# A change to a kernel

A Trainium2 kernel in raw Bass. Each change is traced through the code before it is run; then its result is given, and at the end why.

## The inputs

From the reference program:

~~~python
kernel_name = 'mk_seq_postln_d1_jaxref_r8_14a54f'
~~~

The reference program's inputs, by name, type and shape:

~~~text
L0_attn_hidden_states: float32 [2, 512, 512]
L0_attn_Wq: float32 [512, 4096]
L0_attn_Wk: float32 [512, 1024]
L0_attn_Wv: float32 [512, 1024]
L0_attn_Wo: float32 [4096, 512]
L0_ffn_W_base: float32 [512, 512]
L0_ffn_b_base: float32 [512]
L0_ffn_W_router: float32 [8, 512]
L0_ffn_b_router: float32 [8]
L0_ffn_lora_A: float32 [8, 512, 16]
L0_ffn_lora_B: float32 [8, 16, 512]
~~~

## The kernel

This version passes the check below. Parts that the changes do not touch are left out, as marked.

~~~python
import numpy as np
import concourse.bass as bass
from concourse import mybir
from contextlib import ExitStack
G, B, NI, HG, C = 8, 2, 4, 4, 4
NU, NT = G * B, G * B * NI
SCALE = 128.0 ** -0.5
EPS = 1e-5
NV = 16
TWO15 = 32768.0
DOWN = 2.0 ** -24
BIG = 3.0e38
def v_tile(u, i):
    p, r = divmod(u, 4)
    if u == 0:
        return 0, 4 + i
    if i not in (1, 2):
        return None
    if r == 0:
        return p, 5 + i
    return (p + 1, 2 * r - 3 + i) if p < 3 else None
def v_slot(p, tt):
    return (8 * p + tt) % NV
def new_values(n):
    return [(n + 1) // 2] if n % 2 and (n + 1) // 2 < G // 2 else []
def fetches(u, i):
    g, b = divmod(u, B)
    n = g + 2
    if b and n < G:
        if i == 1:
            return [("wq", n, h) for h in range(HG)] + [("wk", n)] + [("wo", n, h) for h in range(HG)] + [("wv", p, k) for p in new_values(n) for k in range(2)]
    if u == 0 and i == 0:
        return [("wo", 1, h) for h in range(HG)] + [("wv", p, k) for p in new_values(1) for k in range(2)]
    if u == NU - 2:
        return {0: [("lb",), ("wra",)], 1: [("wb", c) for c in range(C)]}.get(i, [])
    return []
def splits(u, i):
    g, b = divmod(u, B)
    n = g + 1
    if n < G:
        if b:
            return {0: [("wo", n, 2), ("wo", n, 3)]}.get(i, [])
        more = [("wv", p, k) for p in new_values(n) for k in range(2)]
        return {1: [("wq", n, 0), ("wk", n)], 2: [("wq", n, h) for h in (1, 2, 3)],
                3: more + [("wo", n, 0), ("wo", n, 1)]}.get(i, [])
    if u == NU - 2:
        return {0: [("lb",)], 1: [("wra",)], 2: [("wb", 0), ("wb", 1)], 3: [("wb", 2), ("wb", 3)]}[i]
    return []
def projections(u, i):
    steps = {0: [("Q", u + 1, 1), ("Q", u + 1, 2)][u == 0:], 1: [("Q", u + 1, 3)], 2: [("Q", u + 2, 0)], 3: [("K", u + 2)]}[i]
    return [x for x in steps if x[1] < NU]
WORK = {"PV": 3, "W": 3, "Q": 12, "K": 12, "Vp": 6, "F": 3}
def shares(others, n):
    total = sum(WORK.get(x[0], 0) for x in others)
    runs, at = [[] for _ in range(n)], 0
    for x in others:
        w = WORK.get(x[0], 0)
        runs[min(n - 1, int(n * (at + w / 2) / total))].append(x)
        at += w
    return runs
def ahead(t, runs):
    for h in range(HG):
        yield ("S", t, h)
# ... lines 64 to 76 left out
def with_maxima(t, runs):
    u, i = divmod(t, NI)
    g, b = divmod(u, B)
    n = 1 if u == 0 else g + 2
    if u == 0 and i == 0:
        runs[3] += [("most", "o", 1), ("most", "v", 1)]
    elif b and n < G and i == 2:
        runs[1] += [("most", "q", n)]
        runs[3] += [("most", "k", n)] + [("most", "v", p) for p in new_values(n)]
    elif b and n < G and i == 3:
        runs[2] += [("most", "o", n)]
    return runs
def reads(name, key):
    if name == "S":
        return [("K_lo", key[0] // NI), ("Q_lo", key[0] // NI, key[1])]
    if name == "PV":
        u = key[0] // NI
        return [("Vp_lo", u // B // 2, 4 * (u % B) + key[1])]
    return [("O_lo", key[0])] if name == "W" else []
# ... lines 96 to 99 left out
        yield from (x for x in held if x in needed)
# ... lines 101 to 105 left out
        elif name in ("K", "Q", "Vp"):
# ... lines 107 to 112 left out
def plan():
    for piece in (("wk", 0), ("x", 0, 0), ("x", 0, 1), ("x", 0, 2), ("x", 0, 3), ("wq", 0, 0), ("wq", 0, 1), ("wq", 0, 2),
                  ("wq", 0, 3), ("x", 1, 0), ("x", 1, 1), ("x", 1, 2), ("x", 1, 3), ("wv", 0, 0), ("wv", 0, 1), ("wo", 0, 0),
                  ("wo", 0, 1), ("wo", 0, 2), ("wo", 0, 3)):
        yield ("fetch", *piece)
    yield ("consts",)
    yield ("rows",)
    yield ("most", "k", 0)
    yield ("most", "x0", 0)
    yield ("most", "x0", 1)
    yield ("most", "x0", 2)
    yield ("warm",)
    yield ("turn", "A")
    yield ("factor", "A")
    yield ("most", "q", 0)
    yield ("turn", "B")
    yield ("wk", 0)
    yield ("x", 0, 0)
    yield ("factor", "B")
# ... lines 132 to 135 left out
    yield ("wq", 0, 1)
    yield ("K", 0)
    yield ("wq", 0, 2)
    yield ("most", "x1", 0)
    yield ("Q", 0, 0)
    yield ("most", "v", 0)
    yield ("wq", 0, 3)
    yield ("Q", 0, 1)
    yield ("turn", "C")
    yield ("S", 0, 0)
    yield ("S", 0, 1)
    yield ("factor", "C")
# ... lines 148 to 168 left out
    yield ("norm", 0, 1)
    yield ("Q", 1, 0)
    yield ("rest", 0, 1)
    yield ("turn", "D")
    for h in range(HG):
        yield ("fetch", "wq", 1, h)
    yield ("fetch", "wk", 1)
    runs = shares([("Vp", 0, 2), ("factor", "D"), ("wo", 0, 0), ("K", 1), ("wo", 0, 1), ("Q", 1, 1), ("wo", 0, 2), ("Vp", 0, 3),
                   ("wo", 0, 3)], 6)
# ... lines 178 to 180 left out
    for t in range(NT):
        u, i = divmod(t, NI)
        g, b = divmod(u, B)
        late = u == NU - 1
        fill = [("W", t - 1, h) for h in range(HG)] if t else []
        fill[0 if i == 1 else len(fill):0 if i == 1 else len(fill)] = projections(u, i)
        if b == 0 and g + 1 < G and i == (g == 0):
            fill[2:2] = [("turn", g + 1)]
            fill[6:6] = [("factor", g + 1)]
        if v_tile(u, i):
            fill += [("Vp", *v_tile(u, i))]
        if u and (i != 1 or u == NU - 2):
            fill[3:3] = splits(u, i)
        pv = [("PV", t, j) for j in range(i + 1)]
        for piece in fetches(u, i):
# ... lines 196 to 274 left out
    yield ("st2", 7)
    yield ("fin", 7)
PIECES = ("wk", "x", "wq", "wv", "wo", "wra", "wb", "lb")
NSC = 6 + 4 * (G - 1)
def column(kind, n):
    if kind == "x":
        return 3 * n
    if n == 0:
        return {"k": 1, "q": 2, "v": 4, "o": 5}[kind]
    return 6 + 4 * (2 * n - 2) + 3 if kind == "v" else 6 + 4 * (n - 1) + "qko".index(kind)
def stage_groups(stage):
    if stage in ("A", "B", "C", "D"):
        return {"A": [("x", 0, 3), ("k", 0, 1)], "B": [("q", 0, 1)], "C": [("x", 1, 1), ("v", 0, 1)], "D": [("o", 0, 1)]}[stage]
    return [(kind, stage, 1) for kind in "qko"] + [("v", p, 1) for p in new_values(stage)]
def maximum_column(kind, n, m=0):
    if kind == "x0":
        return NSC + m
    return column("x", 1) if kind == "x1" else column(kind, n)
def on_dve(name, key):
    if name == "wk":
        return key == (0,)
    if name == "x":
        return key[0] == 0 or key[1] % 2 == 1
    if name == "wq":
        return key in ((0, 0), (0, 2))
    if name == "wv":
        return key == (0, 1)
    return name == "wo" and key[0] == 0 and key[1] % 2 == 0
def on_act_queue(piece):
    return piece in (("x", 0, 1), ("x", 0, 3), ("wq", 0, 1), ("wq", 0, 3))
def raw_slot(name, *key):
    if name == "x":
        return 11 + 4 * key[0] + key[1]
    return {"wq": 0, "wk": 4, "wo": 5, "wv": 9, "lb": 4, "wra": 9, "wb": 0}[name] + (key[-1] if name in ("wq", "wo", "wv", "wb") else 0)
class Seen:
    def __init__(self, engine):
        self.engine, self.most = engine, {}
    def wait_ge(self, sem, n):
        if self.most.get(sem.name, 0) < n:
            self.engine.wait_ge(sem, n)
            self.most[sem.name] = n
def post_ln_block(nc, xT_d, x_d, wq_d, wk_d, wv_d, wo_d, wb_d, wra_d, lb_d, bb_d, br_d, out_d):
    f32, f32r, f16, i32 = mybir.dt.float32, mybir.dt.float32r, mybir.dt.float16, mybir.dt.int32
    ALU, ACT = mybir.AluOpType, mybir.ActivationFunctionType
    ctx = ExitStack()
    with ctx:
        def sb(name, shape, dt=f32):
            return ctx.enter_context(nc.sbuf_tensor(name, shape, dt))
# ... lines 323 to 326 left out
        kT = sb("kT", [128, 2, 2, 512], f16)
        qT = sb("qT", [128, 2, 2, HG, 512], f16)
        v16 = sb("v16", [128, 2, NV, 256], f16)
        rowmax = sb("rowmax", [128, NSC + 3])
        allmax = sb("allmax", [128, NSC])
        bound = sb("bound", [128, NSC])
        power = sb("power", [128, NSC])
        scale_of = sb("scale_of", [128, NSC])
        xpower2 = sb("xpower2", [128, 2])
        xpower = sb("xpower", [128, 2])
        back_of = sb("back_of", [128, G, 4])
        warm = sb("warm", [128, 1])
# ... lines 339 to 342 left out
        y = sb("y", [128, 8, 512])
        mask = sb("mask", [128, 512])
        ident = sb("ident", [128, 128])
        mx = sb("mx", [128, 8])
        rs = sb("rs", [128, 8])
        ri = sb("ri", [128, 2, 8])
        bb = sb("bb", [128, 512])
        br = sb("br", [128, 8])
        ik = sb("ik", [128, 8])
        ones8 = sb("ones8", [128, 8])
        mhalf = sb("mhalf", [128, 1])
# ... lines 354 to 359 left out
        bank = [ctx.enter_context(nc.psum_tensor(f"bank{n}", [128, 512], f32)) for n in range(8)]
# ... lines 361 to 366 left out
        with ExitStack() as early:
            wq = early.enter_context(nc.sbuf_tensor("wq", [128, 2, 2, HG, 512], f16))
            wv = early.enter_context(nc.sbuf_tensor("wv", [128, 2, 1024], f16))
# ... lines 370 to 375 left out
        signals = {
            "K": ["K"], "K_hi": ["kT_hi"], "K_lo": ["kT_lo"], "Q": ["Q"], "Q_hi": ["qT_hi"], "Q_lo": ["qT_lo"],
            "Vp": ["Vp"], "Vp_hi": ["v_hi"], "Vp_lo": ["v_lo"], "O_hi": ["oT_hi"], "O_lo": ["oT_lo"],
            "turn": ["turn"], "factor": ["allmax", "bound", "power", "scales"], "exp": ["exp"], "warm": ["table"],
            "st1": ["st1_bn", "st1_mv", "st1_var", "st1"], "ln1": ["ln1"], "zt": ["zt", "zT_hi", "zT_lo", "zb"],
            "R": ["R"], "base": ["base"],
            "sp": ["ra_half", "ra", "sp0", "sp1", "sp2", "sp3", "sp4", "hw"],
            "ht": ["ht", "hwT_hi", "hwT_lo"],
            "consts": ["mask0", "ident0", "mask", "ident", "mhalf", "ones8", "ik"],
        }
        number, sems, unit = {}, {}, {}
        def count(kind, *key, by=1):
            if kind not in sems:
                sems[kind], number[kind], unit[kind] = ctx.enter_context(nc.semaphore(f"s_{kind}")), {}, by
            number[kind][key] = len(number[kind]) + 1
        def done(kind, *key):
            return sems[kind], number[kind][key] * unit[kind]
        pieces, before, taken = {}, {}, {}
        for name, *key in order:
            if name == "factor":
                if key[0] != "A":
                    count("backs", *key)
                for kind, n, m in stage_groups(*key):
                    if kind == "x":
                        count("xpower", n)
            if name == "fetch":
# ... lines 402 to 409 left out
                    count("scaled", name, *key)
            elif name == "most":
                count("most", *key)
            elif name == "S":
                count("S", *key)
                count("max", *key)
            elif name == "inv":
# ... lines 417 to 453 left out
        def piece_done(name, *key):
            return done("lo_dve" if on_dve(name, key) else "lo_pool", name, *key)
        free = {"S": [(n, None) for n in (0, 1, 2)], "A": [(n, None) for n in (3, 4, 5, 6, 7)]}
        place, freed = {}, {}
        def take(kind, *step):
            place[step], freed[step] = free[kind].pop(0)
        def give(kind, step, *event):
            free[kind].append((place[step], event))
        for step in order:
# ... lines 463 to 473 left out
            elif name == "turn":
                take("S", *step)
            elif name == "factor":
                give("S", ("turn", *key), "allmax", *key)
            elif name == "PV":
                if key[1] == 0:
                    take("A", "PV", key[0])
# ... lines 481 to 517 left out
        def halves(name, key):
            if name == "x":
                return [xT[:, s, key[1], key[0] * 512:(key[0] + 1) * 512] for s in range(2)]
            if name == "wk":
                return [wk[:, key[0] % 2, s, :] for s in range(2)]
            if name == "wq":
                return [wq[:, key[0] % 2, s, key[1], :] for s in range(2)]
            if name == "wv":
                return [wv[:, s, key[1] * 512:(key[1] + 1) * 512] for s in range(2)]
            if name == "wo":
                return [wo[:, key[0] % 2, s, key[1], :] for s in range(2)]
            return wra if name == "wra" else wb[key[0]] if name == "wb" else lb
        def scale_for(name, key):
            if name in ("wra", "wb", "lb"):
                return None
            kind, n = name[-1], key[0]
            stage = {"x": ("A", "C")[n % 2], "k": "A", "q": "B", "v": "C", "o": "D"}[kind]
            if kind != "x" and n:
                stage = 2 * n - 1 if kind == "v" else n
            c = column(kind, n)
            return scale_of[:, c:c + 1], stage
        def raw_of(name, key, blocks=False):
            at = raw_slot(name, *key)
            r = extra[:, at - 11, :] if at > 10 else raw[:, 512 * at:512 * at + (544 if name == "wra" else 512)]
            parts = {"wk": C, "wq": C, "wv": 2, "wra": C}.get(name)
            return r.rearrange("p (c n) -> p c n", c=parts) if parts and blocks else r
        def halves_of_probs(t, h):
            w = 128 * (t % NI + 1)
            both = p16[:, h // 2, 0:4 * w].rearrange("p (s h n) -> p s h n", s=2, h=2)
            return both[:, 0, h % 2, :], both[:, 1, h % 2, :]
        def turned_of(t, j, s):
            w = 128 * (t % NI + 1)
            two = 2 * (t % 2)
            x = pT16[:, two:two + 2, 0:4 * w].rearrange("p a (s h n) -> p a s h n", s=2, h=2)
            return x[:, :, s, :, j * 128:(j + 1) * 128]
        def most_pieces(kind, n):
            if kind == "x0":
                return [("x", 0, c) for c in ((0, 1), (2,), (3,))[n]]
            if kind == "x1":
                return [("x", 1, c) for c in range(C)]
            if kind == "k":
                return [("wk", n)]
            return [("w" + kind, n, h) for h in range(2 if kind == "v" else HG)]
        def most_input(kind, n):
            at, to = (raw_slot(*most_pieces(kind, n)[m]) for m in (0, -1))
            return extra[:, at - 11:to - 10, :].rearrange("p a n -> p (a n)") if at > 10 else raw[:, 512 * at:512 * (to + 1)]
        def score_scale(t):
            u = t // NI
            return back_of[:, u // B, u % B:u % B + 1]
        def scales_back(g, x):
            return done("backs", g if g else "BCD"[x])
        def psum(*step):
            return bank[place[step]]
        block = ctx.enter_context(nc.Block())
        @block.sync
        def _(eng):
            sp_ = Seen(eng)
            for name, *key in order:
                key = tuple(key)
                if name == "fetch":
                    if not on_act_queue(key):
                        for piece in before[key]:
                            sp_.wait_ge(*piece_done(*piece))
                        eng.dma_start(raw_of(key[0], key[1:], True), source(key[0], key[1:])).then_inc(sems[f"raw{pieces[key]}"], 16)
                elif name == "rows":
                    eng.dma_start(bb[:, :], bb_d.rearrange("(a n) -> a n", a=1).to_broadcast([128, 512])).then_inc(sems["bb"], 16)
                    eng.dma_start(br[:, :], br_d.rearrange("(a n) -> a n", a=1).to_broadcast([128, 8])).then_inc(sems["br"], 16)
                    eng.dma_start(y[:, :, :], x_d.rearrange("(k p) n -> p k n", p=128)).then_inc(sems["rows"], 16)
                elif name == "rest":
# ... lines 587 to 595 left out
                    eng.dma_start_transpose(
                        pT16[:, 2 * (t % 2) + q, 0:cols].rearrange("p (c n) -> p c n", n=128),
                        p16[:, q, 0:cols]).then_inc(sems[f"turned{q}"], 16)
                elif name == "fin":
                    k, = key
# ... lines 601 to 604 left out
        def _(eng):
            pool = Seen(eng)
            for name, *key in order:
                key = tuple(key)
                if name == "consts":
                    eng.memset(mask[:, :], 0.0).then_inc(sems["mask0"], 1)
                    eng.memset(ident[:, :], 0.0).then_inc(sems["ident0"], 1)
                    pool.wait_ge(*done("mask0"))
                    eng.affine_select(out=mask[:, 384:512], in_=mask[:, 384:512], compare_op=ALU.is_ge, fill=-BIG,
                                      base=0, pattern=[[-1, 128]], channel_multiplier=1).then_inc(sems["mask"], 1)
                    pool.wait_ge(*done("ident0"))
                    eng.affine_select(out=ident[:, :], in_=ident[:, :], compare_op=ALU.not_equal, fill=1.0,
                                      base=0, pattern=[[-1, 128]], channel_multiplier=1).then_inc(sems["ident"], 1)
                    eng.memset(mhalf[:, :], -0.5).then_inc(sems["mhalf"], 1)
                    eng.memset(ones8[:, :], 1.0).then_inc(sems["ones8"], 1)
                    for m in range(8):
                        made = eng.memset(ik[:, m:m + 1], 1.0 / (m + 1))
                    made.then_inc(sems["ik"], 1)
                elif name in PIECES and not on_dve(name, key):
                    hi, lo = halves(name, key)
                    scale = scale_for(name, key)
                    pool.wait_ge(*done("hi", name, *key))
                    if scale:
                        pool.wait_ge(*done("scales", scale[1]))
                        eng.tensor_scalar(raw_of(name, key), raw_of(name, key), scale[0], None,
                                          ALU.mult).then_inc(sems["scaled"], 1)
                        pool.wait_ge(*done("scaled", name, *key))
                    eng.tensor_tensor(out=lo, in0=raw_of(name, key), in1=hi if scale else hi.bitcast(f32),
                                      op=ALU.subtract).then_inc(sems["lo_pool"], 1)
                elif name == "st1":
                    k, = key
                    n = k % 4
                    pool.wait_ge(*done("st1_mv", k))
                    eng.tensor_scalar(vs[:, n:n + 1], mv[:, n, 1:2], EPS, None, ALU.add).then_inc(sems["st1_var"], 1)
                    pool.wait_ge(*done("st1_var", k))
                    pool.wait_ge(*done("mhalf"))
                    eng.tensor_tensor(out=rstd[:, n:n + 1], in0=vs[:, n:n + 1], in1=mhalf[:, :],
                                      op=ALU.pow).then_inc(sems["st1"], 1)
                elif name == "zt":
                    k, = key
                    pool.wait_ge(*done("bb"))
                    pool.wait_ge(*done("zt", k))
                    eng.tensor_tensor(out=y[:, k, :], in0=y[:, k, :], in1=bb[:, :], op=ALU.add).then_inc(sems["zb"], 1)
                elif name == "st2" or name == "F" and key[0] < 5:
                    k, = key
                    n = k % 4
                    pool.wait_ge(*done("st2_mv", k))
                    eng.tensor_scalar(vs[:, 4 + n:5 + n], mv[:, 4 + n, 1:2], EPS, None, ALU.add).then_inc(sems["st2_var"], 1)
                    pool.wait_ge(*done("st2_var", k))
                    eng.tensor_tensor(out=rstd[:, 4 + n:5 + n], in0=vs[:, 4 + n:5 + n], in1=mhalf[:, :],
                                      op=ALU.pow).then_inc(sems["st2"], 1)
# ... lines 656 to 689 left out
                    eng.activation(warm[:, :], mhalf[:, :], ACT.Exp).then_inc(sems["table"], 1)
# ... lines 691 to 717 left out
                                   accum_out=rs[:, k:k + 1]).then_inc(sems["exp"], 1)
# ... lines 719 to 758 left out
        def _(eng):
            dve = Seen(eng)
            for name, *key in order:
                key = tuple(key)
                if name in PIECES and on_dve(name, key):
                    hi, lo = halves(name, key)
                    scale = scale_for(name, key)
                    dve.wait_ge(*done("scales", scale[1]))
                    dve.wait_ge(*done("hi", name, *key))
                    eng.scalar_tensor_tensor(out=lo, in0=raw_of(name, key), scalar=scale[0], in1=hi, op0=ALU.mult,
                                             op1=ALU.subtract).then_inc(sems["lo_dve"], 1)
                elif name == "K_lo":
                    dve.wait_ge(*done("kT_hi", *key))
                    u, = key
                    eng.scalar_tensor_tensor(out=kT[:, u % 2, 1, :], in0=psum("K", u)[:, :], scalar=DOWN, in1=kT[:, u % 2, 0, :],
                                             op0=ALU.mult, op1=ALU.subtract).then_inc(sems["kT_lo"], 1)
                elif name == "Q_lo":
                    u, h = key
                    dve.wait_ge(*done("qT_hi", u, h))
                    eng.scalar_tensor_tensor(out=qT[:, u % 2, 1, h, :], in0=psum("Q", u, h)[:, :], scalar=DOWN,
                                             in1=qT[:, u % 2, 0, h, :], op0=ALU.mult, op1=ALU.subtract).then_inc(sems["qT_lo"], 1)
                elif name == "Vp_lo":
                    p, tt = key
                    s = v_slot(p, tt)
                    dve.wait_ge(*done("v_hi", p, tt))
                    eng.scalar_tensor_tensor(
                        out=v16[:, 1, s, :], in0=psum("Vp", p, tt)[:, 0:256], scalar=DOWN,
                        in1=v16[:, 0, s, :], op0=ALU.mult, op1=ALU.subtract).then_inc(sems["v_lo"], 1)
                elif name == "most":
                    kind, n = key
                    for piece in most_pieces(kind, n):
                        dve.wait_ge(*done(f"raw{pieces[piece]}", *piece))
                    c = maximum_column(kind, n, n if kind == "x0" else 0)
                    eng.tensor_reduce(out=rowmax[:, c:c + 1], in_=most_input(kind, n), axis=mybir.AxisListType.X, op=ALU.max,
                                      apply_absolute_value=True).then_inc(sems["most"], 1)
                elif name == "factor":
                    stage, = key
                    groups = stage_groups(stage)
                    cols = [column(*x[:2]) for x in groups]
                    c0, c1 = cols[0], cols[-1] + 1
                    dve.wait_ge(*done("turn", stage))
                    if stage == "A":
                        eng.tensor_reduce(out=allmax[:, 0:1], in_=psum("turn", "A")[:, 0:384], axis=mybir.AxisListType.X, op=ALU.max)
                        made = eng.tensor_reduce(out=allmax[:, 1:2], in_=psum("turn", "A")[:, 384:512],
                                                 axis=mybir.AxisListType.X, op=ALU.max)
                    else:
                        made = eng.tensor_reduce(
                            out=allmax[:, c0:c1], in_=psum("turn", stage)[:, 0:128 * (c1 - c0)].rearrange("p (a n) -> p a n", n=128),
                            axis=mybir.AxisListType.X, op=ALU.max)
                    made.then_inc(sems["allmax"], 1)
                    dve.wait_ge(*done("allmax", stage))
                    eng.tensor_scalar(bound[:, c0:c1], allmax[:, c0:c1], 2.0 ** -40, None, ALU.max).then_inc(sems["bound"], 1)
                    dve.wait_ge(*done("bound", stage))
                    eng.tensor_scalar(power[:, c0:c1].bitcast(i32), bound[:, c0:c1].bitcast(i32), 0x7f800000, None,
                                      ALU.bitwise_and).then_inc(sems["power"], 1)
                    dve.wait_ge(*done("power", stage))
                    made = eng.tensor_scalar(scale_of[:, c0:c1].bitcast(i32), power[:, c0:c1].bitcast(i32), -1.0, float(268 << 23),
                                             ALU.mult, ALU.add).then_inc(sems["scales"], 1)
                    for b in range(B):
                        if ("x", b) in [x[:2] for x in groups]:
                            px = power[:, column("x", b):column("x", b) + 1]
                            eng.tensor_scalar(xpower[:, b:b + 1], px, 2.0 ** -18, None, ALU.mult)
                            made = eng.tensor_scalar(xpower2[:, b:b + 1], px, px, -SCALE * 2.0 ** -8, ALU.mult,
                                                     ALU.mult).then_inc(sems["xpower"], 1)
                            dve.wait_ge(*done("xpower", b))
                    n = 0 if stage in ("A", "B", "C", "D") else stage
                    pq, pk, po, pv = (power[:, column(kind, m):column(kind, m) + 1] for kind, m in (
                        ("q", n), ("k", n), ("o", n), ("v", n // 2)))
                    if stage in ("B", "C"):
                        b = "BC".index(stage)
                        made = eng.tensor_scalar(back_of[:, 0, b:b + 1], xpower2[:, b:b + 1], pq, pk, ALU.mult, ALU.mult)
                    elif stage not in ("A", "D"):
                        made = eng.tensor_scalar(back_of[:, n, 0:2], xpower2[:, :], pq, pk, ALU.mult, ALU.mult)
                    if stage not in ("A", "B", "C"):
                        made = eng.tensor_scalar(back_of[:, n, 2:4], xpower[:, :], pv, po, ALU.mult, ALU.mult)
                    if stage != "A":
                        made.then_inc(sems["backs"], 1)
                elif name == "S":
                    t, h = key
                    w = 128 * (t % NI + 1)
                    k = 4 * (t % 2) + h
                    dve.wait_ge(*done("mask"))
                    if t:
                        dve.wait_ge(*done("p_lo", t - 1, h // 2))
                    dve.wait_ge(*scales_back(t // NI // B, t // NI % B))
                    dve.wait_ge(*done("S", t, h))
                    eng.tensor_tensor_reduce(
                        out=pr[:, h, 0:w], in0=psum("S", t, h)[:, 0:w], in1=mask[:, 512 - w:512], scale=score_scale(t), scalar=BIG,
                        op0=ALU.add, op1=ALU.min, accum_out=mx[:, k:k + 1]).then_inc(sems["max"], 1)
                elif name == "inv":
                    t, q = key
                    k = 4 * (t % 2) + 2 * q
                    dve.wait_ge(*done("exp", t, 2 * q + 1))
                    eng.reciprocal(ri[:, 0, k:k + 2], rs[:, k:k + 2]).then_inc(sems["ri0"], 1)
                    dve.wait_ge(*done("ri0", t, q))
                    eng.tensor_scalar(ri[:, 1, k:k + 2], ri[:, 0, k:k + 2], TWO15, None, ALU.mult).then_inc(sems["ri"], 1)
                elif name == "rest":
                    t, q = key
# ... lines 857 to 865 left out
                elif name == "O_lo":
                    t, = key
                    dve.wait_ge(*done("oT_hi", t))
                    eng.scalar_tensor_tensor(
                        out=oT[:, t % 2, 1, :], in0=psum("PV", t)[:, :], scalar=1 / TWO15, in1=oT[:, t % 2, 0, :],
                        op0=ALU.mult, op1=ALU.subtract).then_inc(sems["oT_lo"], 1)
                elif name == "W" and key[1] == HG - 1:
                    t = key[0]
# ... lines 874 to 940 left out
                    eng.tensor_tensor(out=y[:, k, :], in0=psum("base", k)[:, :], in1=y[:, k, :],
                                      op=ALU.add).then_inc(sems["y2"], 1)
# ... lines 943 to 950 left out
        def _(eng):
            pe = Seen(eng)
            half3 = ((0, 0), (0, 1), (1, 0))
            for name, *key in order:
# ... lines 955 to 999 left out
                elif name == "S":
# ... lines 1001 to 1003 left out
                    out = psum("S", t, h)[:, 0:w]
                    pe.wait_ge(*done("kT_lo", u))
                    pe.wait_ge(*done("qT_lo", u, h))
                    for q, k in half3:
                        made = eng.matmul(out, qT[:, u % 2, q, h, i * 128:(i + 1) * 128], kT[:, u % 2, k, 0:w], start=q + k == 0, stop=q == 1)
                    made.then_inc(sems["S"], 1)
                elif name == "PV":
# ... lines 1011 to 1014 left out
                    cols = slice((g % 2) * 128, (g % 2) * 128 + 128)
                    pe.wait_ge(*done("v_lo", g // 2, 4 * b + j))
                    for q in range(2):
                        pe.wait_ge(*done(f"turned{q}", t))
                    out = psum("PV", t)[:, :].rearrange("p (a h n) -> p a h n", a=2, h=2)
                    for a, p in half3:
# ... lines 1021 to 1024 left out
                elif name == "W":
                    t, h = key
                    g = t // NI // B
                    pe.wait_ge(*piece_done("wo", g, h))
                    pe.wait_ge(*done("oT_lo", t))
                    for a, w in half3:
                        made = eng.matmul(psum("W", t)[:, :], oT[:, t % 2, a, h * 128:(h + 1) * 128], wo[:, g % 2, w, h, :],
                                          start=h == 0 and a + w == 0, stop=h == HG - 1 and a == 1)
                    if h == HG - 1:
                        made.then_inc(sems["W"], 1)
                elif name == "turn":
                    stage, = key
                    at = 0
                    for kind, n, m in stage_groups(stage):
                        kind = kind + str(n) if kind == "x" else kind
                        for k in range(m):
                            of = (kind, k if kind == "x0" else 0 if kind == "x1" else n)
                            pe.wait_ge(*done("most", *of))
                            c = maximum_column(*of, k)
                            made = eng.matmul(psum("turn", stage)[:, 128 * at:128 * (at + 1)],
                                              rowmax[:, c:c + 1].to_broadcast([128, 128]), ident[:, :], start=True, stop=True)
                            at += 1
                    made.then_inc(sems["turn"], 1)
                elif name == "zt":
                    k, = key
                    out = psum("zt", k)
                    pe.wait_ge(*done("ln1", k))
                    for c in range(C):
                        made = eng.transpose(out[:, c * 128:(c + 1) * 128], y[:, k, c * 128:(c + 1) * 128], ident[:, :])
                    made.then_inc(sems["zt"], 1)
                elif name == "base":
                    k, c0, c1 = key
                    pe.wait_ge(*done("zT_lo", k))
                    for c in range(c0, c1):
                        pe.wait_ge(*piece_done("wb", c))
                        for z, w in half3:
                            made = eng.matmul(psum("base", k)[:, :], zT[z][:, k % 2, c * 128:(c + 1) * 128], wb[c][w],
                                              start=c == 0 and z + w == 0, stop=False)
                    if c1 == C:
                        made.then_inc(sems["base"], 1)
                elif name == "R":
                    k, = key
                    out = psum("R", k)[:, 0:272].rearrange("p (a n) -> p a n", a=2)
                    pe.wait_ge(*piece_done("wra"))
                    pe.wait_ge(*done("zT_lo", k))
                    for c in range(C):
                        for z in range(2):
# ... lines 1072 to 1074 left out
                elif name == "ht":
                    k, = key
                    pe.wait_ge(*done("hw", k))
                    eng.transpose(psum("ht", k)[:, 0:128], hw[:, k % 2, :], ident[:, :]).then_inc(sems["ht"], 1)
                elif name == "F":
                    k, = key
                    pe.wait_ge(*piece_done("lb"))
                    pe.wait_ge(*done("hwT_lo", k))
                    for h, w in half3:
                        made = eng.matmul(psum("base", k)[:, :], hwT[h][:, k % 2, :], lb[w], start=False, stop=h == 1)
                    made.then_inc(sems["F"], 1)
def kernel(L0_attn_hidden_states, L0_attn_Wq, L0_attn_Wk, L0_attn_Wv, L0_attn_Wo, L0_ffn_W_base, L0_ffn_b_base,
# ... lines 1087 to 1101 left out
    args = [nc.dram_tensor(f"in_{n}", a.shape, mybir.dt.from_np(a.dtype), kind="ExternalInput").ap()
            for n, a in arrays.items()]
    args.append(nc.dram_tensor("out", (1024, 512), mybir.dt.float32, kind="ExternalOutput").ap())
# ... lines 1105 to 1108 left out
~~~

## The check

Each version is built for the chip and then run in the instruction-level simulator with its race detector on. The run must end, and the outputs must be finite and agree with the reference within bounds. A version can fail by a data race, a semaphore race, a deadlock, NaN or inf, wrong values, a read of memory that it has not written, or a refusal by the build. The simulator fills memory that was never written with NaN and refuses most reads of bytes that still belong to an earlier tile. The race detector takes semaphore waits and drains, with what follows from them, as order. Queue order serves between TensorE's matmuls and transposes, except in the row-tile case below; on another engine it does not order a compute instruction's write after an earlier compute instruction's read, whatever the distance. It also counts as data races, when nothing orders them, two engines on one PSUM bank and 32-partition quadrant, reads included; two matmuls from different row tiles of one tiling mode into one bank and quadrant; and two Pool instructions in which different Q7 cores both read or both write the same 16 partitions, the cores being counted from each operand's start partition. A wait on an engine's compute instruction covers its earlier compute instructions. Most reads of SBUF or PSUM bytes last written under another tensor's name are refused, padding included.

## Change 1, to the kernel above

~~~diff
--- before.py
+++ after.py
@@ -77,14 +77,28 @@
 def with_maxima(t, runs):
     u, i = divmod(t, NI)
     g, b = divmod(u, B)
-    n = 1 if u == 0 else g + 2
-    if u == 0 and i == 0:
-        runs[3] += [("most", "o", 1), ("most", "v", 1)]
+    n = g + 2
+    if t == 0:
+        runs[3] += [("bits", ("qk", 1))]
+    elif t == 1:
+        runs[0][0:0] = [("turn", ("qk", 1))]
+        runs[1] += [("factor", ("qk", 1))]
+    elif t == 2:
+        runs[1] += [("most", "v", 1)]
+        runs[5] += [("most", "o", 1), ("bits", ("ov", 1))]
+    elif t == 3:
+        runs[0] += [("turn", ("ov", 1))]
+        runs[1] += [("factor", ("ov", 1))]
     elif b and n < G and i == 2:
         runs[1] += [("most", "q", n)]
-        runs[3] += [("most", "k", n)] + [("most", "v", p) for p in new_values(n)]
+        runs[3] += [("most", "k", n), ("bits", ("qk", n))] + [("most", "v", p) for p in new_values(n)]
     elif b and n < G and i == 3:
-        runs[2] += [("most", "o", n)]
+        runs[0] += [("turn", ("qk", n))]
+        runs[2] += [("most", "o", n), ("bits", ("ov", n))]
+        runs[4] += [("factor", ("qk", n))]
+    elif b == 0 and 0 < g < G - 1 and i == 0:
+        runs[0] += [("turn", ("ov", g + 1))]
+        runs[3] += [("factor", ("ov", g + 1))]
     return runs
 def reads(name, key):
     if name == "S":
@@ -118,13 +132,15 @@
     yield ("consts",)
     yield ("rows",)
     yield ("most", "k", 0)
-    yield ("most", "x0", 0)
-    yield ("most", "x0", 1)
-    yield ("most", "x0", 2)
+    yield ("most", "x", 0, 0)
+    yield ("most", "x", 0, 1)
+    yield ("most", "x", 0, 2)
+    yield ("bits", "A")
     yield ("warm",)
     yield ("turn", "A")
     yield ("factor", "A")
     yield ("most", "q", 0)
+    yield ("bits", "B")
     yield ("turn", "B")
     yield ("wk", 0)
     yield ("x", 0, 0)
@@ -136,11 +152,12 @@
     yield ("wq", 0, 1)
     yield ("K", 0)
     yield ("wq", 0, 2)
-    yield ("most", "x1", 0)
+    yield ("most", "x", 1)
     yield ("Q", 0, 0)
     yield ("most", "v", 0)
     yield ("wq", 0, 3)
     yield ("Q", 0, 1)
+    yield ("bits", "C")
     yield ("turn", "C")
     yield ("S", 0, 0)
     yield ("S", 0, 1)
@@ -169,6 +186,7 @@
     yield ("norm", 0, 1)
     yield ("Q", 1, 0)
     yield ("rest", 0, 1)
+    yield ("bits", "D")
     yield ("turn", "D")
     for h in range(HG):
         yield ("fetch", "wq", 1, h)
@@ -184,9 +202,6 @@
         late = u == NU - 1
         fill = [("W", t - 1, h) for h in range(HG)] if t else []
         fill[0 if i == 1 else len(fill):0 if i == 1 else len(fill)] = projections(u, i)
-        if b == 0 and g + 1 < G and i == (g == 0):
-            fill[2:2] = [("turn", g + 1)]
-            fill[6:6] = [("factor", g + 1)]
         if v_tile(u, i):
             fill += [("Vp", *v_tile(u, i))]
         if u and (i != 1 or u == NU - 2):
@@ -275,21 +290,15 @@
     yield ("st2", 7)
     yield ("fin", 7)
 PIECES = ("wk", "x", "wq", "wv", "wo", "wra", "wb", "lb")
-NSC = 6 + 4 * (G - 1)
-def column(kind, n):
-    if kind == "x":
-        return 3 * n
-    if n == 0:
-        return {"k": 1, "q": 2, "v": 4, "o": 5}[kind]
-    return 6 + 4 * (2 * n - 2) + 3 if kind == "v" else 6 + 4 * (n - 1) + "qko".index(kind)
-def stage_groups(stage):
-    if stage in ("A", "B", "C", "D"):
-        return {"A": [("x", 0, 3), ("k", 0, 1)], "B": [("q", 0, 1)], "C": [("x", 1, 1), ("v", 0, 1)], "D": [("o", 0, 1)]}[stage]
-    return [(kind, stage, 1) for kind in "qko"] + [("v", p, 1) for p in new_values(stage)]
-def maximum_column(kind, n, m=0):
-    if kind == "x0":
-        return NSC + m
-    return column("x", 1) if kind == "x1" else column(kind, n)
+STAGES = {"A": [("x", 0), ("k", 0)], "B": [("q", 0)], "C": [("x", 1), ("v", 0)], "D": [("o", 0)]}
+for n in range(1, G):
+    STAGES["qk", n] = [("q", n), ("k", n)]
+    STAGES["ov", n] = [("o", n)] + [("v", m) for m in new_values(n)]
+COLUMN = {x: c for c, x in enumerate(x for stage in STAGES.values() for x in stage)}
+STAGE = {x: stage for stage, found in STAGES.items() for x in found}
+NSC = len(COLUMN)
+def columns(stage):
+    return COLUMN[STAGES[stage][0]], COLUMN[STAGES[stage][-1]] + 1
 def on_dve(name, key):
     if name == "wk":
         return key == (0,)
@@ -314,7 +323,7 @@
             self.engine.wait_ge(sem, n)
             self.most[sem.name] = n
 def post_ln_block(nc, xT_d, x_d, wq_d, wk_d, wv_d, wo_d, wb_d, wra_d, lb_d, bb_d, br_d, out_d):
-    f32, f32r, f16, i32 = mybir.dt.float32, mybir.dt.float32r, mybir.dt.float16, mybir.dt.int32
+    f32, f32r, f16, bf16, i32 = mybir.dt.float32, mybir.dt.float32r, mybir.dt.float16, mybir.dt.bfloat16, mybir.dt.int32
     ALU, ACT = mybir.AluOpType, mybir.ActivationFunctionType
     ctx = ExitStack()
     with ctx:
@@ -327,9 +336,10 @@
         kT = sb("kT", [128, 2, 2, 512], f16)
         qT = sb("qT", [128, 2, 2, HG, 512], f16)
         v16 = sb("v16", [128, 2, NV, 256], f16)
-        rowmax = sb("rowmax", [128, NSC + 3])
-        allmax = sb("allmax", [128, NSC])
+        rowmax = sb("rowmax", [128, NSC])
+        xmax = sb("xmax", [128, 3])
         bound = sb("bound", [128, NSC])
+        rowpower = sb("rowpower", [128, NSC])
         power = sb("power", [128, NSC])
         scale_of = sb("scale_of", [128, NSC])
         xpower2 = sb("xpower2", [128, 2])
@@ -343,6 +353,7 @@
         y = sb("y", [128, 8, 512])
         mask = sb("mask", [128, 512])
         ident = sb("ident", [128, 128])
+        ident16 = sb("ident16", [128, 128], bf16)
         mx = sb("mx", [128, 8])
         rs = sb("rs", [128, 8])
         ri = sb("ri", [128, 2, 8])
@@ -376,12 +387,12 @@
         signals = {
             "K": ["K"], "K_hi": ["kT_hi"], "K_lo": ["kT_lo"], "Q": ["Q"], "Q_hi": ["qT_hi"], "Q_lo": ["qT_lo"],
             "Vp": ["Vp"], "Vp_hi": ["v_hi"], "Vp_lo": ["v_lo"], "O_hi": ["oT_hi"], "O_lo": ["oT_lo"],
-            "turn": ["turn"], "factor": ["allmax", "bound", "power", "scales"], "exp": ["exp"], "warm": ["table"],
+            "bits": ["bound", "rowpower"], "turn": ["turn"], "factor": ["power", "scales"], "exp": ["exp"], "warm": ["table"],
             "st1": ["st1_bn", "st1_mv", "st1_var", "st1"], "ln1": ["ln1"], "zt": ["zt", "zT_hi", "zT_lo", "zb"],
             "R": ["R"], "base": ["base"],
             "sp": ["ra_half", "ra", "sp0", "sp1", "sp2", "sp3", "sp4", "hw"],
             "ht": ["ht", "hwT_hi", "hwT_lo"],
-            "consts": ["mask0", "ident0", "mask", "ident", "mhalf", "ones8", "ik"],
+            "consts": ["mask0", "ident0", "mask", "ident", "mhalf", "ones8", "ik", "ident16_0", "ident16"],
         }
         number, sems, unit = {}, {}, {}
         def count(kind, *key, by=1):
@@ -395,7 +406,7 @@
             if name == "factor":
                 if key[0] != "A":
                     count("backs", *key)
-                for kind, n, m in stage_groups(*key):
+                for kind, n in STAGES[key[0]]:
                     if kind == "x":
                         count("xpower", n)
             if name == "fetch":
@@ -410,6 +421,11 @@
                     count("scaled", name, *key)
             elif name == "most":
                 count("most", *key)
+            elif name == "bits":
+                if key[0] == "A":
+                    count("most", "x", 0)
+                for kind in signals[name]:
+                    count(kind, *key)
             elif name == "S":
                 count("S", *key)
                 count("max", *key)
@@ -474,7 +490,7 @@
             elif name == "turn":
                 take("S", *step)
             elif name == "factor":
-                give("S", ("turn", *key), "allmax", *key)
+                give("S", ("turn", *key), "power", *key)
             elif name == "PV":
                 if key[1] == 0:
                     take("A", "PV", key[0])
@@ -530,12 +546,9 @@
         def scale_for(name, key):
             if name in ("wra", "wb", "lb"):
                 return None
-            kind, n = name[-1], key[0]
-            stage = {"x": ("A", "C")[n % 2], "k": "A", "q": "B", "v": "C", "o": "D"}[kind]
-            if kind != "x" and n:
-                stage = 2 * n - 1 if kind == "v" else n
-            c = column(kind, n)
-            return scale_of[:, c:c + 1], stage
+            of = (name[-1], key[0])
+            c = COLUMN[of]
+            return scale_of[:, c:c + 1], STAGE[of]
         def raw_of(name, key, blocks=False):
             at = raw_slot(name, *key)
             r = extra[:, at - 11, :] if at > 10 else raw[:, 512 * at:512 * at + (544 if name == "wra" else 512)]
@@ -550,22 +563,20 @@
             two = 2 * (t % 2)
             x = pT16[:, two:two + 2, 0:4 * w].rearrange("p a (s h n) -> p a s h n", s=2, h=2)
             return x[:, :, s, :, j * 128:(j + 1) * 128]
-        def most_pieces(kind, n):
-            if kind == "x0":
-                return [("x", 0, c) for c in ((0, 1), (2,), (3,))[n]]
-            if kind == "x1":
-                return [("x", 1, c) for c in range(C)]
+        def most_pieces(kind, n, m=None):
+            if kind == "x":
+                return [("x", n, c) for c in (range(C) if m is None else ((0, 1), (2,), (3,))[m])]
             if kind == "k":
                 return [("wk", n)]
             return [("w" + kind, n, h) for h in range(2 if kind == "v" else HG)]
-        def most_input(kind, n):
-            at, to = (raw_slot(*most_pieces(kind, n)[m]) for m in (0, -1))
+        def most_input(*of):
+            at, to = (raw_slot(*most_pieces(*of)[m]) for m in (0, -1))
             return extra[:, at - 11:to - 10, :].rearrange("p a n -> p (a n)") if at > 10 else raw[:, 512 * at:512 * (to + 1)]
         def score_scale(t):
             u = t // NI
             return back_of[:, u // B, u % B:u % B + 1]
         def scales_back(g, x):
-            return done("backs", g if g else "BCD"[x])
+            return done("backs", ("ov" if x == 2 else "qk", g) if g else "BCD"[x])
         def psum(*step):
             return bank[place[step]]
         block = ctx.enter_context(nc.Block())
@@ -615,6 +626,10 @@
                     pool.wait_ge(*done("ident0"))
                     eng.affine_select(out=ident[:, :], in_=ident[:, :], compare_op=ALU.not_equal, fill=1.0,
                                       base=0, pattern=[[-1, 128]], channel_multiplier=1).then_inc(sems["ident"], 1)
+                    eng.memset(ident16[:, :], 0.0).then_inc(sems["ident16_0"], 1)
+                    pool.wait_ge(*done("ident16_0"))
+                    eng.affine_select(out=ident16[:, :], in_=ident16[:, :], compare_op=ALU.not_equal, fill=1.0,
+                                      base=0, pattern=[[-1, 128]], channel_multiplier=1).then_inc(sems["ident16"], 1)
                     eng.memset(mhalf[:, :], -0.5).then_inc(sems["mhalf"], 1)
                     eng.memset(ones8[:, :], 1.0).then_inc(sems["ones8"], 1)
                     for m in range(8):
@@ -785,54 +800,52 @@
                         out=v16[:, 1, s, :], in0=psum("Vp", p, tt)[:, 0:256], scalar=DOWN,
                         in1=v16[:, 0, s, :], op0=ALU.mult, op1=ALU.subtract).then_inc(sems["v_lo"], 1)
                 elif name == "most":
-                    kind, n = key
-                    for piece in most_pieces(kind, n):
+                    for piece in most_pieces(*key):
                         dve.wait_ge(*done(f"raw{pieces[piece]}", *piece))
-                    c = maximum_column(kind, n, n if kind == "x0" else 0)
-                    eng.tensor_reduce(out=rowmax[:, c:c + 1], in_=most_input(kind, n), axis=mybir.AxisListType.X, op=ALU.max,
+                    to = xmax[:, key[2]:key[2] + 1] if len(key) > 2 else rowmax[:, COLUMN[key]:COLUMN[key] + 1]
+                    eng.tensor_reduce(out=to, in_=most_input(*key), axis=mybir.AxisListType.X, op=ALU.max,
                                       apply_absolute_value=True).then_inc(sems["most"], 1)
+                elif name == "bits":
+                    stage, = key
+                    c0, c1 = columns(stage)
+                    if stage == "A":
+                        for m in range(3):
+                            dve.wait_ge(*done("most", "x", 0, m))
+                        eng.tensor_reduce(out=rowmax[:, c0:c0 + 1], in_=xmax[:, :], axis=mybir.AxisListType.X,
+                                          op=ALU.max).then_inc(sems["most"], 1)
+                    for of in STAGES[stage]:
+                        dve.wait_ge(*done("most", *of))
+                    eng.tensor_scalar(bound[:, c0:c1], rowmax[:, c0:c1], 2.0 ** -40, None, ALU.max).then_inc(sems["bound"], 1)
+                    dve.wait_ge(*done("bound", stage))
+                    eng.tensor_scalar(rowpower[:, c0:c1].bitcast(i32), bound[:, c0:c1].bitcast(i32), 0x7f800000, None,
+                                      ALU.bitwise_and).then_inc(sems["rowpower"], 1)
                 elif name == "factor":
                     stage, = key
-                    groups = stage_groups(stage)
-                    cols = [column(*x[:2]) for x in groups]
-                    c0, c1 = cols[0], cols[-1] + 1
+                    c0, c1 = columns(stage)
                     dve.wait_ge(*done("turn", stage))
-                    if stage == "A":
-                        eng.tensor_reduce(out=allmax[:, 0:1], in_=psum("turn", "A")[:, 0:384], axis=mybir.AxisListType.X, op=ALU.max)
-                        made = eng.tensor_reduce(out=allmax[:, 1:2], in_=psum("turn", "A")[:, 384:512],
-                                                 axis=mybir.AxisListType.X, op=ALU.max)
-                    else:
-                        made = eng.tensor_reduce(
-                            out=allmax[:, c0:c1], in_=psum("turn", stage)[:, 0:128 * (c1 - c0)].rearrange("p (a n) -> p a n", n=128),
-                            axis=mybir.AxisListType.X, op=ALU.max)
-                    made.then_inc(sems["allmax"], 1)
-                    dve.wait_ge(*done("allmax", stage))
-                    eng.tensor_scalar(bound[:, c0:c1], allmax[:, c0:c1], 2.0 ** -40, None, ALU.max).then_inc(sems["bound"], 1)
-                    dve.wait_ge(*done("bound", stage))
-                    eng.tensor_scalar(power[:, c0:c1].bitcast(i32), bound[:, c0:c1].bitcast(i32), 0x7f800000, None,
-                                      ALU.bitwise_and).then_inc(sems["power"], 1)
+                    eng.tensor_reduce(out=power[:, c0:c1], in_=psum("turn", stage)[:, 0:128 * (c1 - c0)].rearrange("p (a n) -> p a n", n=128),
+                                      axis=mybir.AxisListType.X, op=ALU.max).then_inc(sems["power"], 1)
                     dve.wait_ge(*done("power", stage))
-                    made = eng.tensor_scalar(scale_of[:, c0:c1].bitcast(i32), power[:, c0:c1].bitcast(i32), -1.0, float(268 << 23),
-                                             ALU.mult, ALU.add).then_inc(sems["scales"], 1)
-                    for b in range(B):
-                        if ("x", b) in [x[:2] for x in groups]:
-                            px = power[:, column("x", b):column("x", b) + 1]
-                            eng.tensor_scalar(xpower[:, b:b + 1], px, 2.0 ** -18, None, ALU.mult)
-                            made = eng.tensor_scalar(xpower2[:, b:b + 1], px, px, -SCALE * 2.0 ** -8, ALU.mult,
-                                                     ALU.mult).then_inc(sems["xpower"], 1)
+                    eng.tensor_scalar(scale_of[:, c0:c1].bitcast(i32), power[:, c0:c1].bitcast(i32), -1.0, float(268 << 23),
+                                      ALU.mult, ALU.add).then_inc(sems["scales"], 1)
+                    p = {of: power[:, c:c + 1] for of, c in COLUMN.items()}
+                    for kind, b in STAGES[stage]:
+                        if kind == "x":
+                            eng.tensor_scalar(xpower[:, b:b + 1], p[kind, b], 2.0 ** -18, None, ALU.mult)
+                            eng.tensor_scalar(xpower2[:, b:b + 1], p[kind, b], p[kind, b], -SCALE * 2.0 ** -8, ALU.mult,
+                                              ALU.mult).then_inc(sems["xpower"], 1)
                             dve.wait_ge(*done("xpower", b))
-                    n = 0 if stage in ("A", "B", "C", "D") else stage
-                    pq, pk, po, pv = (power[:, column(kind, m):column(kind, m) + 1] for kind, m in (
-                        ("q", n), ("k", n), ("o", n), ("v", n // 2)))
                     if stage in ("B", "C"):
                         b = "BC".index(stage)
-                        made = eng.tensor_scalar(back_of[:, 0, b:b + 1], xpower2[:, b:b + 1], pq, pk, ALU.mult, ALU.mult)
-                    elif stage not in ("A", "D"):
-                        made = eng.tensor_scalar(back_of[:, n, 0:2], xpower2[:, :], pq, pk, ALU.mult, ALU.mult)
-                    if stage not in ("A", "B", "C"):
-                        made = eng.tensor_scalar(back_of[:, n, 2:4], xpower[:, :], pv, po, ALU.mult, ALU.mult)
+                        out, x, one, two = back_of[:, 0, b:b + 1], xpower2[:, b:b + 1], ("q", 0), ("k", 0)
+                    elif stage == "D":
+                        out, x, one, two = back_of[:, 0, 2:4], xpower[:, :], ("v", 0), ("o", 0)
+                    elif stage != "A":
+                        n = stage[1]
+                        out, x = (back_of[:, n, 0:2], xpower2[:, :]) if stage[0] == "qk" else (back_of[:, n, 2:4], xpower[:, :])
+                        one, two = (("q", n), ("k", n)) if stage[0] == "qk" else (("v", n // 2), ("o", n))
                     if stage != "A":
-                        made.then_inc(sems["backs"], 1)
+                        eng.tensor_scalar(out, x, p[one], p[two], ALU.mult, ALU.mult).then_inc(sems["backs"], 1)
                 elif name == "S":
                     t, h = key
                     w = 128 * (t % NI + 1)
@@ -1034,16 +1047,13 @@
                         made.then_inc(sems["W"], 1)
                 elif name == "turn":
                     stage, = key
-                    at = 0
-                    for kind, n, m in stage_groups(stage):
-                        kind = kind + str(n) if kind == "x" else kind
-                        for k in range(m):
-                            of = (kind, k if kind == "x0" else 0 if kind == "x1" else n)
-                            pe.wait_ge(*done("most", *of))
-                            c = maximum_column(*of, k)
-                            made = eng.matmul(psum("turn", stage)[:, 128 * at:128 * (at + 1)],
-                                              rowmax[:, c:c + 1].to_broadcast([128, 128]), ident[:, :], start=True, stop=True)
-                            at += 1
+                    c0, c1 = columns(stage)
+                    pe.wait_ge(*done("ident16"))
+                    pe.wait_ge(*done("rowpower", stage))
+                    for c in range(c0, c1):
+                        upper = rowpower[:, c:c + 1].bitcast(bf16)[:, 1:2]
+                        made = eng.matmul(psum("turn", stage)[:, 128 * (c - c0):128 * (c - c0 + 1)], upper.to_broadcast([128, 128]),
+                                          ident16[:, :], start=True, stop=True)
                     made.then_inc(sems["turn"], 1)
                 elif name == "zt":
                     k, = key
~~~

### Trace

1. The hunks, in the diff's order:
 - `with_maxima`: new `bits` steps. `turn`/`factor` are keyed by `("qk", n)` and `("ov", n)` and placed in runs 0, 1, 3 and 4.
 - `plan`: `most x0/x1` become `("most","x",0,m)` and `("most","x",1)`. `bits` goes before turns A, B, C and D, and the old `turn`/`factor` insertions in `fill` go.
 - `column`, `stage_groups`, `maximum_column` become `STAGES`, `COLUMN`, `STAGE`, `columns`.
 - Buffers: `allmax` goes, `rowmax` loses 7 columns, and `xmax`, `rowpower`, `ident16` (bf16) are new.
 - Semaphores: `rowpower`, `ident16_0`, `ident16` are new, `allmax` goes, and `bound` moves to `bits`.
 - The bank of a turn is given back on `power`. `scale_for`, `most_pieces`, `most_input`, `scales_back` take new keys.
 - Pool builds `ident16`. DVE gets a `bits` branch and a shorter `factor`. PE `turn` uses bf16 operands.

2. Columns. A gives x0=0, k0=1; B q0=2; C x1=3, v0=4; D o0=5. Then qk1 is 6,7 and ov1 is o1=8, v1=9; qk2 is 10,11 and ov2 is o2=12. The total is 6 + 7·3 + 3 = 30, which equals the old `6 + 4*(G-1)` less no column: 6+28=34. The two differ by 4, because the old layout kept a v slot for every n and left four unused. Every stage in `STAGES` is contiguous, so `columns` covers exactly its members. `new_values` gives v1, v2, v3 for n=1, 3, 5, and `("v", n // 2)` for n=1..7 asks for v0,1,1,2,2,3,3. All exist, each computed in its own or an earlier stage.

3. Semaphore `most`. Order on DVE: k0=1, (x,0,0)=2, (x,0,1)=3, (x,0,2)=4, and the reduce in bits A counts `("x", 0)`=5. Could the reduce read stale `xmax`? It waits for 2, 3, 4, then writes `rowmax[:, 0:1]`. The loop over `STAGES["A"]` waits 5 before `bound` reads. `len(key) > 2` picks `xmax` only for the three partial keys; `("x", 1)` goes to column 3. This closes.

4. Inside `bits`: `bound` is written, `dve.wait_ge(*done("bound", stage))`, then `rowpower` is written with its own increment. The removed PE waits on `most` are replaced by `pe.wait_ge(*done("rowpower", stage))`, which follows them all. Nothing rewrites a `rowpower` column, so there is no write after read.

5. Does `bits` count twice? `count` on an existing key would set it to len+1 and hang the waiter. The printed `elif name == "bits"` stands in the same chain as `most` and `S`, so a later `elif` arm cannot also match. The chain's tail is left out.

6. Producer order for qk1. `bits ("qk",1)` is in run 3 of t=0 and needs `most q 1` and `most k 1`. Their fetches stand before the first `shares`; the most steps are in left-out lines, and the old turn 1 at t=1 needed them too. The turn is at the front of t=1, the factor at the end of run 1. The old fill at t=1 began Q, W, turn, W, W, W, factor, so the factor stood after 24 units of the fill's work; the new place is not plainly later.

7. ov1: `wo 1` and `wv 1` are fetched at t=0, `most v 1` and `most o 1` come at t=2, with bits after both, and turn then factor at t=3 in runs 0 and 1. The splits naming them are for u=0, i=3, and for u=1, i=0. How u=0 splits are placed is left out (`if u and ...` excludes them here). Runs 4 and 5 must exist; the printed `shares(..., 6)` shows six for the first list, the others are left out.

8. A middle trip, g=1, b=1 (u=3), n=3. i=1 fetches; i=2 does q, then k, bits qk3, then v2; i=3 does turn qk3 (run 0), most o3 and bits ov3 (run 2), factor qk3 (run 4). At g=2, b=0, i=0: turn and factor `("ov", 3)`. Splits of stage 3 run at g=2, b=0, i=1 and i=2 (wq, wk), i=3 (wv 2, wo 0,1) and b=1, i=0 (wo 2,3), all after their factors. The last trip: g=5 makes qk7, and g=6 satisfies `0 < g < G - 1` for ov7. g=7 is excluded, and nothing is left waiting.

9. Raw slots: could Pool's in-place `scaled` write overtake DVE's `most`? Pool waits `scales` of the stage, which follows turn, `rowpower`, and every `most` of that stage. `before` for the next fetch waits the lo pieces, later still. Ordered.

10. PSUM. A turn writes at most 256 columns now, in one bank. `power` is incremented by the reduce that reads the bank, so giving the bank on `power` covers the last reader. Each matmul has start=True; the Trainium skill's PSUM page says that clears written-bits over the bank but not data, and nothing accumulates here. qk turns hold an S bank over four runs, out of three banks. Whether `free["S"]` empties depends on left-out give lines; every printed user gives back at or soon after its reader.

11. Values. out[m,n] = sum over k of rowpower[k]·ident[k,n] = rowpower[n]. After `& 0x7f800000` the mantissa is zero, so the upper 16 bits are the whole value, exact in bf16; element 1 of the bf16 view is the upper half in little-endian order. The maximum of floored powers is the floored power of the maximum, as before. The 2^-40 floor is a power of two and commutes with both. So `power` has the old value.

12. Operand legality. The bf16 view starts at 4c+2 bytes, a multiple of 2, which the SBUF page of the Trainium skill allows. Both operands are bf16, the output fp32 in PSUM. A stationary step of 0 was used before in fp32. The narrowing `bitcast` is builder behaviour not printed; the indexing matches a last dimension of 2.

13. `ident16`: memset, `wait ident16_0`, affine_select with `ident16`, PE waits it. Does PE still have order on `ident` for the fp32 transposes? The affine_select of `ident` is earlier on Pool than that of `ident16`, and a wait covers earlier instructions. Closed by `pe.wait_ge(*done("ident16"))`.

14. DVE `factor`. `power`, wait, `scale_of`. `xpower` has no increment, but `xpower2` follows and is waited with `dve.wait_ge(*done("xpower", b))`. Stage B reads q0, k0; C x1 with q0, k0; D xpower with v0, o0; all were waited when made. `backs` increments once per non-A stage and is counted once. S for g waits `("qk", g)`; x=2 picks `("ov", g)`, whose write is `back_of[:, g, 2:4]`. The remaining stage strings compare safely with tuples.

15. Space: 34+3 columns of `rowmax` become 30, four other tensors shrink by 4 columns or are swapped, and `ident16` adds 256 bytes. Growth is about 200 bytes; the total cannot be formed. Semaphores grow by two.

16. Weighing. No printed line yields a fault. The riskiest new access is PE reading the upper half of `rowpower`, closed by the `rowpower` wait and the mask. Doubts that remain are run counts, S bank supply and the u=0 splits, all in unseen lines. The forecast is that the version passes.

Verdict before the run: it passes the check (chance of passing: 81 in 100).

### Result

The version passed the check.

## Why change 1 passed

A near version deadlocked:

~~~text
DeadlockException: Deadlock detected!
simulate(): machine quiescent with 44 timeline(s) still parked — deadlock:
  core 0 I-1035: parked on SemWait { wait: SyncWait { sync_type: semaphore, id: 151, ant_name: Some("s_max"), wait_mode: sem_ge_imm, wait_value: Some(1), wait_reg: None }, receive_overhead_ns: 8 }
  core 0 I-2827: parked on SemWait { wait: SyncWait { sync_type: semaphore, id: 139, ant_name: Some("s_backs"), wait_mode: sem_ge_imm, wait_value: Some(2), wait_reg: None }, receive_overhead_ns: 11 }
[cut]
~~~

From that version to this one:

~~~diff
--- before.py
+++ after.py
@@ -388,5 +388,5 @@
             "K": ["K"], "K_hi": ["kT_hi"], "K_lo": ["kT_lo"], "Q": ["Q"], "Q_hi": ["qT_hi"], "Q_lo": ["qT_lo"],
             "Vp": ["Vp"], "Vp_hi": ["v_hi"], "Vp_lo": ["v_lo"], "O_hi": ["oT_hi"], "O_lo": ["oT_lo"],
-            "bits": ["bound", "rowpower"], "turn": ["turn"], "factor": ["power", "scales", "backs"], "exp": ["exp"], "warm": ["table"],
+            "bits": ["bound", "rowpower"], "turn": ["turn"], "factor": ["power", "scales"], "exp": ["exp"], "warm": ["table"],
             "st1": ["st1_bn", "st1_mv", "st1_var", "st1"], "ln1": ["ln1"], "zt": ["zt", "zT_hi", "zT_lo", "zb"],
             "R": ["R"], "base": ["base"],
@@ -405,4 +405,6 @@
         for name, *key in order:
             if name == "factor":
+                if key[0] != "A":
+                    count("backs", *key)
                 for kind, n in STAGES[key[0]]:
                     if kind == "x":
~~~

The semaphore `backs` is the easiest place to break. Its numbers are given while the program is laid out, in one place, and its increments are issued in the DVE `factor` branch, in another. That branch adds one only under `if stage != "A"`. The layout matches it with `if key[0] != "A": count("backs", *key)`, so B is number 1, C is 2, D is 3, and each later `qk` or `ov` stage takes one more.

The near version put `"backs"` in the `"factor"` signals list, which also numbered stage A. B then became 2, while factors A and B together deliver one increment. The plan issues `("S", 0, 0)` before `("factor", "C")`. DVE therefore reaches `dve.wait_ge(*scales_back(...))` for B and waits for 2. The next increment comes from factor C, later on the same queue. The message shows this as `s_backs` with `wait_value: Some(2)`. The `s_max` wait for 1 is likely a consumer of the maximum that this first S would have signalled.

The deciding rule comes from the code: a number that is waited for must count exactly the increments issued up to its own. The message confirms the stall.

The other new path also holds: PE waits `rowpower` and `ident16` before reading either operand, and the masked powers are exact in bf16.

On a chip. No chip run of this version is shown, and a pass in the simulator leaves that open.

The trace in hindsight. The forecast was right. Step 14 decided it: `backs` "increments once per non-A stage and is counted once", though it quoted neither guard. Step 2 is false where it says 30 "equals the old `6 + 4*(G-1)` less no column": the old value is 34, and the same step then gives the difference of 4. Step 10 says "every printed user gives back at or soon after its reader", but the only `give` call printed is the one for turns, so that was a guess. The same step says that qk turns hold an S bank over four runs, which is false for `("qk", 1)`: its turn is in run 0 and its factor in run 1. Steps 5, 6, 7 and 10 leaned on left-out lines. The pass settles, for the simulator, the run counts, the S bank supply, the placing of the u=0 pieces and the acceptance of the narrowing bitcast.

To carry over. When a refactor moves a semaphore's increments in a kernel that numbers its waits in a separate pass, count both sides stage by stage, including any stage that skips the increment, and see whether the missing one lies behind the wait on the same queue.
